# A change to a kernel

A Trainium2 kernel in Tile. Each change is traced through the code before it is run; then its result is given, and at the end why.

## The kernel

This version passes the check below.

~~~python
from contextlib import ExitStack
import concourse.bass as bass
import concourse.tile as tile
from concourse import mybir
from concourse.masks import make_identity
from concourse._compat import with_exitstack
FP = mybir.dt.float32
BF = mybir.dt.bfloat16
I32 = mybir.dt.int32
AF = mybir.ActivationFunctionType
OP = mybir.AluOpType
AX = mybir.AxisListType
NEG = -1.0e30
EPS = 1.0e-5
LEAD = 40
@with_exitstack
def kernel_body(
    ctx: ExitStack,
    tc: tile.TileContext,
    x: bass.AP,
    adj: bass.AP,
    w0: bass.AP,
    a0: bass.AP,
    w1: bass.AP,
    a1: bass.AP,
    w2: bass.AP,
    a2: bass.AP,
    mlp1_w: bass.AP,
    mlp1_b: bass.AP,
    mlp2_w: bass.AP,
    mlp2_b: bass.AP,
    w_fc: bass.AP,
    a_fc: bass.AP,
    w_hand: bass.AP,
    a_hand: bass.AP,
    out: bass.AP,
):
    nc = tc.nc
    B, N, F = x.shape
    P = 128
    NT = N // P
    KF = F // P
    H = mlp1_w.shape[1]
    KH = H // P
    NH = a2.shape[0]
    D = F // NH
    const = ctx.enter_context(tc.tile_pool(name="const", bufs=1))
    work = ctx.enter_context(tc.tile_pool(name="work", bufs=2))
    psum = ctx.enter_context(tc.tile_pool(name="psum", bufs=1, space=bass.MemoryType.PSUM))
    def bank_tr():
        return psum.tile([P, NT, P], FP, tag="tr", name="tr", bufs=3)
    def bank_mm():
        return psum.tile([P, N], FP, tag="mm", name="mm", bufs=2)
    def bank_av():
        return psum.tile([P, N], FP, tag="av", name="av", bufs=3)
    ident = const.tile([P, P], FP, name="ident")
    make_identity(nc, ident)
    neg_half = const.tile([P, NT], FP, name="neg_half")
    nc.vector.memset(neg_half, -0.5)
    minus1 = const.tile([P, 1], FP, name="minus1")
    nc.vector.memset(minus1, -1.0)
    def load_x(b):
        t = work.tile([P, NT, F], FP, tag="x", name="x", bufs=4)
        nc.sync.dma_start(t, x[b].rearrange("(t p) f -> p t f", p=P))
        return t
    xts = {0: load_x(0), 1: load_x(1)}
    adj_sb = work.tile([P, NT, N], I32, tag="u", name="adj", bufs=3)
    nc.sync.dma_start(adj_sb, adj.rearrange("(t p) j -> p t j", p=P))
    m_pos = const.tile([P, NT, N], BF, name="m_pos")
    nc.vector.tensor_scalar(m_pos, adj_sb, 0.0, NEG, op0=OP.is_le, op1=OP.mult)
    m_nz = const.tile([P, NT, N], BF, name="m_nz")
    nc.vector.tensor_scalar(m_nz, adj_sb, 0.0, NEG, op0=OP.is_equal, op1=OP.mult)
    m_self = const.tile([P, NT, N], BF, name="m_self")
    nc.gpsimd.affine_select(
        out=m_self, in_=m_pos, pattern=[[P, NT], [-1, N]], base=0, channel_multiplier=1,
        compare_op=OP.not_equal, fill=0.0,
    )
    row_nz = const.tile([P, NT], FP, name="row_nz")
    nc.vector.tensor_reduce(row_nz, m_nz, AX.X, OP.max)
    nc.vector.tensor_scalar(row_nz, row_nz, -0.5, None, op0=OP.is_gt)
    def load_w(w, name, extra):
        kt, cols = w.shape[0] // P, w.shape[1]
        t = const.tile([P, kt, cols + extra], FP, name=name)
        nc.sync.dma_start(t[:, :, :cols], w.rearrange("(k p) f -> p k f", p=P))
        return t
    def project(dst, wt, a_cols, cols):
        kt, ft, n = wt.shape[1], cols // P, dst.shape[2]
        for k in range(kt):
            p = bank_tr()
            for f in range(ft):
                nc.tensor.transpose(p[:, f, :], wt[:, k, f * P:(f + 1) * P], ident)
            wT = work.tile([P, NT, P], FP, tag="e", name="wT", bufs=4)
            nc.scalar.copy(wT[:, :ft, :], p[:, :ft, :])
            q = bank_mm()
            for f in range(ft):
                nc.tensor.matmul(q[:, :n], wT[:, f, :], a_cols[:, f, :], start=(f == 0), stop=(f == ft - 1))
            nc.vector.tensor_copy(dst[:, k, :], q[:, :n])
    def load_a(a, name):
        ft = a.shape[0] // (2 * P)
        t = const.tile([P, ft, 2], FP, name=name)
        for s in range(2):
            nc.sync.dma_start(
                t[:, :, s:s + 1],
                a[s * ft * P:(s + 1) * ft * P, :].rearrange("(t p) o -> p t o", p=P),
            )
        return t
    W0 = load_w(w0, "W0", 2)
    project(W0[:, :, F:], W0, load_a(a0, "A0"), F)
    W1 = load_w(w1, "W1", 2)
    project(W1[:, :, F:], W1, load_a(a1, "A1"), F)
    W2 = load_w(w2, "W2", 2 * NH)
    A2 = const.tile([P, KF, 2 * NH], FP, name="A2")
    nc.vector.memset(A2, 0.0)
    for h in range(NH):
        t, r = divmod(h * D, P)
        for s in range(2):
            nc.sync.dma_start(
                A2[r:r + D, t, s * NH + h:s * NH + h + 1],
                a2[h:h + 1, s * D:(s + 1) * D].rearrange("o d -> d o"),
            )
    project(W2[:, :, F:], W2, A2, F)
    WM1 = load_w(mlp1_w, "WM1", 0)
    WFC = load_w(w_fc, "WFC", 2)
    project(WFC[:, :, H:], WFC, load_a(a_fc, "AFC"), H)
    WM2 = load_w(mlp2_w, "WM2", 0)
    WHA = load_w(w_hand, "WHA", 2)
    project(WHA[:, :, F:], WHA, load_a(a_hand, "AHA"), F)
    b1 = const.tile([P, KH], FP, name="b1")
    b2 = const.tile([P, KF], FP, name="b2")
    with nc.allow_non_contiguous_dma(reason="bias vectors onto partitions"):
        nc.sync.dma_start(b1, mlp1_b.rearrange("(t p) -> p t", p=P))
        nc.sync.dma_start(b2, mlp2_b.rearrange("(t p) -> p t", p=P))
    def small(shape, name):
        return work.tile([P] + shape, FP, tag=name, name=name, bufs=4)
    def norm_t(xt):
        st = small([NT, 6], "st")
        mv = small([NT, 2], "mv")
        for t in range(NT):
            nc.vector.bn_stats(st[:, t, :], xt[:, t, :])
            nc.vector.bn_aggr(mv[:, t, :], st[:, t, :])
        ve = small([NT], "ve")
        nc.gpsimd.tensor_scalar_add(ve, mv[:, :, 1], EPS)
        rs = small([NT], "rs")
        nc.gpsimd.tensor_tensor(rs, ve, neg_half, OP.pow)
        yield
        xn = work.tile([P, NT, F], FP, tag="xn", name="xn")
        for t in range(NT):
            nc.vector.tensor_scalar(
                xn[:, t, :], xt[:, t, :], mv[:, t, 0:1], rs[:, t:t + 1], op0=OP.subtract, op1=OP.mult
            )
        hT = work.tile([P, KF, N], FP, tag="hT", name="hT")
        for k in range(KF):
            p = bank_tr()
            for t in range(NT):
                nc.tensor.transpose(p[:, t, :], xn[:, t, k * P:(k + 1) * P], ident)
            nc.scalar.activation(hT[:, k, :], p.rearrange("p t i -> p (t i)"), AF.Relu)
        yield
        return hT
    def linear(inT, w, cols):
        kt = inT.shape[1]
        hs = work.tile([P, NT, cols], FP, tag="hs", name="hs")
        for t in range(NT):
            n = min(cols, N)
            p = bank_mm()
            for k in range(kt):
                nc.tensor.matmul(
                    p[:, :n], inT[:, k, t * P:(t + 1) * P], w[:, k, :n], start=(k == 0), stop=(k == kt - 1)
                )
            if t % 2 == 0:
                nc.scalar.copy(hs[:, t, :n], p[:, :n])
            else:
                nc.vector.tensor_copy(hs[:, t, :n], p[:, :n])
            yield
        if cols > N:
            r = cols - N
            p = bank_mm()
            for t in range(NT):
                for k in range(kt):
                    nc.tensor.matmul(
                        p[:, t * r:(t + 1) * r], inT[:, k, t * P:(t + 1) * P], w[:, k, N:],
                        start=(k == 0), stop=(k == kt - 1),
                    )
            nc.vector.tensor_copy(hs[:, :, N:], p[:, :NT * r].rearrange("p (t r) -> p t r", r=r))
        return hs
    def linear_t(inT, w, bias, name):
        kt, ft = inT.shape[1], w.shape[2] // P
        o = work.tile([P, ft, N], FP, tag=name, name=name, bufs=2)
        for f in range(ft):
            p = bank_mm()
            for k in range(kt):
                nc.tensor.matmul(p, w[:, k, f * P:(f + 1) * P], inT[:, k, :], start=(k == 0), stop=(k == kt - 1))
            nc.scalar.activation(o[:, f, :], p, AF.Relu, bias=bias[:, f:f + 1])
            yield
        return o
    def attention(hs, i_col, j_col, alpha, mask):
        s_i = hs[:, :, i_col]
        p = bank_tr()
        for t in range(NT):
            nc.tensor.transpose(p[:, t, :], hs[:, t, j_col:j_col + 1].to_broadcast([P, P]), ident)
        sj = work.tile([P, N], FP, tag="sj", name="sj", bufs=3)
        nc.scalar.copy(sj, p.rearrange("p t i -> p (t i)"))
        yield
        asi = small([NT], "asi")
        nc.vector.tensor_scalar_mul(asi, s_i, alpha)
        nz = small([NT], "nz")
        nm = small([NT], "nm")
        if mask is None:
            mx = small([1], "mx1")
            nc.vector.tensor_reduce(mx, sj, AX.X, OP.max)
            nc.vector.tensor_scalar(nz, s_i, mx, -1.0, op0=OP.add, op1=OP.mult)
            rows = [sj] * NT
        else:
            u = work.tile([P, NT, N], FP, tag="u", name="u", bufs=3)
            for t in range(NT):
                nc.gpsimd.tensor_add(u[:, t, :], sj, mask[:, t, :])
            mx = small([NT], "mx")
            nc.vector.tensor_reduce(mx, u, AX.X, OP.max)
            nc.vector.scalar_tensor_tensor(nz, mx, -1.0, s_i, op0=OP.mult, op1=OP.subtract)
            rows = [u[:, t, :] for t in range(NT)]
        nc.vector.scalar_tensor_tensor(nm, nz, alpha, nz, op0=OP.mult, op1=OP.min)
        yield
        w = work.tile([P, NT, N], FP, tag="w", name="w")
        den = small([NT], "den")
        for t in range(NT):
            e = work.tile([P, N], FP, tag="e", name="e", bufs=4)
            nc.scalar.activation(e, rows[t], AF.Identity, bias=asi[:, t:t + 1], scale=alpha)
            nc.vector.scalar_tensor_tensor(e, rows[t], hs[:, t, i_col:i_col + 1], e, op0=OP.add, op1=OP.max)
            nc.scalar.activation(w[:, t, :], e, AF.Exp, bias=nm[:, t:t + 1], accum_out=den[:, t:t + 1])
            if t % 2:
                yield
        rden = small([NT], "rden")
        nc.vector.reciprocal(rden, den)
        wT = work.tile([P, NT, N], FP, tag="wT", name="wT")
        for j in range(NT):
            p = bank_tr()
            for t in range(NT):
                nc.tensor.transpose(p[:, t, :], w[:, t, j * P:(j + 1) * P], ident)
            src = p.rearrange("p t i -> p (t i)")
            if j % 2 == 0:
                nc.vector.tensor_copy(wT[:, j, :], src)
            else:
                nc.scalar.copy(wT[:, j, :], src)
            if j % 2:
                yield
        return wT, rden
    def aggregate(p, wT, hs, t, c0, c1):
        for j in range(NT):
            nc.tensor.matmul(
                p, wT[:, j, t * P:(t + 1) * P], hs[:, j, c0:c1], start=(j == 0), stop=(j == NT - 1)
            )
    def ytile():
        return work.tile([P, N], FP, tag="y", name="y", bufs=8)
    def etile():
        return work.tile([P, N], FP, tag="el", name="el", bufs=4)
    def elu_plus1(y, twice):
        q = etile()
        nc.vector.tensor_scalar_min(q, y, 0.0)
        nc.scalar.activation(q, q, AF.Exp)
        if twice:
            nc.scalar.activation(q, q, AF.Exp, bias=minus1)
        nc.vector.scalar_tensor_tensor(y, y, 0.0, q, op0=OP.max, op1=OP.add)
    TP = N // F
    def averages(wT, rden, hs, t0):
        p = bank_av()
        for i in range(TP):
            aggregate(p[:, i * F:(i + 1) * F], wT, hs, t0 + i, 0, F)
        y = ytile()
        for i in range(TP):
            s = rden[:, t0 + i:t0 + i + 1]
            nc.vector.tensor_scalar_mul(y[:, i * F:(i + 1) * F], p[:, i * F:(i + 1) * F], s)
        return y
    def rows_of(xt, t0):
        return xt[:, t0:t0 + TP, :].rearrange("p t f -> p (t f)")
    def layer0(xt):
        hs = yield from linear((yield from norm_t(xt)), W0, F + 2)
        wT, rden = yield from attention(hs, F, F + 1, 0.2, m_self)
        for t0 in range(0, NT, TP):
            y = averages(wT, rden, hs, t0)
            elu_plus1(y, False)
            xr = rows_of(xt, t0)
            nc.vector.scalar_tensor_tensor(xr, y, -1.0, xr, op0=OP.add, op1=OP.add)
            yield
    def layer1(xt):
        hs = yield from linear((yield from norm_t(xt)), W1, F + 2)
        wT, rden = yield from attention(hs, F, F + 1, 0.01, m_nz)
        for t0 in range(0, NT, TP):
            y = averages(wT, rden, hs, t0)
            xr = rows_of(xt, t0)
            nc.vector.scalar_tensor_tensor(xr, y, 0.0, xr, op0=OP.max, op1=OP.add)
            yield
    def layer2(xt):
        hs = yield from linear((yield from norm_t(xt)), W2, F + 2 * NH)
        ys = [ytile() for _ in range(0, NT, TP)]
        for h in range(NH):
            wT, rden = yield from attention(hs, F + h, F + NH + h, 0.2, m_nz)
            rz = small([NT], "rz")
            nc.vector.tensor_mul(rz, rden, row_nz)
            p = bank_av()
            for t in range(NT):
                aggregate(p[:, t * D:(t + 1) * D], wT, hs, t, h * D, (h + 1) * D)
            for i, y in enumerate(ys):
                t0 = i * TP
                nc.vector.tensor_mul(
                    y.rearrange("p (t f) -> p t f", f=F)[:, :, h * D:(h + 1) * D],
                    p[:, t0 * D:(t0 + TP) * D].rearrange("p (t d) -> p t d", d=D),
                    rz[:, t0:t0 + TP].unsqueeze(2).to_broadcast([P, TP, D]),
                )
            yield
        for i, y in enumerate(ys):
            elu_plus1(y, False)
            xr = rows_of(xt, i * TP)
            nc.vector.scalar_tensor_tensor(xr, y, -1.0, xr, op0=OP.add, op1=OP.add)
            yield
    def layer3(xt):
        oT = yield from linear_t((yield from norm_t(xt)), WM1, b1, "oT")
        hs = yield from linear(oT, WFC, H + 2)
        wT, rden = yield from attention(hs, H, H + 1, 0.2, None)
        ys = []
        for t in range(NT):
            p = bank_av()
            aggregate(p, wT, hs, t, 0, H)
            y = ytile()
            nc.vector.tensor_scalar_mul(y, p, rden[:, t:t + 1])
            elu_plus1(y, True)
            ys.append(y)
            yield
        for f in range(KH):
            p = bank_tr()
            for t in range(NT):
                nc.tensor.transpose(p[:, t, :], ys[t][:, f * P:(f + 1) * P], ident)
            nc.vector.scalar_tensor_tensor(
                oT[:, f, :], p.rearrange("p t i -> p (t i)"), -1.0, oT[:, f, :], op0=OP.add, op1=OP.add
            )
        yield
        rT = yield from linear_t(oT, WM2, b2, "rT")
        hs = yield from linear(rT, WHA, F + 2)
        wT, rden = yield from attention(hs, F, F + 1, 0.2, m_pos)
        for t0 in range(0, NT, TP):
            y = averages(wT, rden, hs, t0)
            elu_plus1(y, True)
            p = bank_tr()
            pf = p.rearrange("p t i -> p (t i)")
            for i in range(TP):
                for k in range(KF):
                    nc.tensor.transpose(
                        p[:, i * KF + k, :], rT[:, k, (t0 + i) * P:(t0 + i + 1) * P], ident
                    )
            nc.vector.scalar_tensor_tensor(y, pf, -1.0, y, op0=OP.add, op1=OP.add)
            xr = rows_of(xt, t0)
            nc.vector.scalar_tensor_tensor(xr, y, 0.0, xr, op0=OP.max, op1=OP.add)
            yield
    def batch(b):
        xt = xts.pop(b)
        if b + 2 < B:
            xts[b + 2] = load_x(b + 2)
        for layer in (layer0, layer1, layer2, layer3):
            yield from layer(xt)
        nc.sync.dma_start(out[b].rearrange("(t p) f -> p t f", p=P), xt)
    def stream(first):
        for b in range(first, B, 2):
            yield from batch(b)
    lead, trail = stream(0), stream(1)
    for _ in range(LEAD):
        next(lead)
    live = [lead, trail]
    while live:
        for g in list(live):
            if next(g, live) is live:
                live.remove(g)
_INS = [
    "x", "adj", "L0_gnn_W", "L0_gnn_a", "L1_gnn_W", "L1_gnn_a", "L2_gnn_W", "L2_gnn_a",
    "L3_gnn_mlp1_w", "L3_gnn_mlp1_b", "L3_gnn_mlp2_w", "L3_gnn_mlp2_b",
    "L3_gnn_W_fc", "L3_gnn_a_fc", "L3_gnn_W_hand", "L3_gnn_a_hand",
]
def kernel(**inputs):
    import numpy as _np
    import concourse.bacc as _bacc
    from concourse.bass_utils import run_bass_kernel_spmd as _run
    nc = _bacc.Bacc("TRN2", target_bir_lowering=False, num_devices=1)
    arrays, args = {}, []
    for name in _INS:
        a = _np.ascontiguousarray(inputs[name])
        arrays[f"in_{name}_dram"] = a
        args.append(
            nc.dram_tensor(f"in_{name}_dram", a.shape, mybir.dt.from_np(a.dtype), kind="ExternalInput").ap()
        )
    args.append(nc.dram_tensor("out_0_dram", arrays["in_x_dram"].shape, FP, kind="ExternalOutput").ap())
    with tile.TileContext(nc) as tc:
        kernel_body(tc, *args)
    r = _run(nc, [arrays], core_ids=[0])
    return r.results[0]["out_0_dram"]
~~~

## The check

Each version is built for the chip and then run in the instruction-level simulator with its race detector on. The run must end, and the outputs must be finite and agree with the reference within bounds. A version can fail by a data race, a semaphore race, a deadlock, NaN or inf, wrong values, a read of memory that it has not written, or a refusal by the build. The simulator fills memory that was never written with NaN and refuses most reads of bytes that still belong to an earlier tile. Tile gives a tile its slot at its first write; tiles of one tag take their slots in the order in which the code first writes them, while other ready work may be reordered; a deadlock over slots is found when the kernel is built.

## Change 1, to the kernel above

~~~diff
--- before.py
+++ after.py
@@ -10,9 +10,10 @@
 AF = mybir.ActivationFunctionType
 OP = mybir.AluOpType
 AX = mybir.AxisListType
-NEG = -1.0e30
+NEG = -(2.0 ** 100)
 EPS = 1.0e-5
-LEAD = 40
+NS = 3
+LEAD = 27
 @with_exitstack
 def kernel_body(
     ctx: ExitStack,
@@ -48,11 +49,11 @@
     work = ctx.enter_context(tc.tile_pool(name="work", bufs=2))
     psum = ctx.enter_context(tc.tile_pool(name="psum", bufs=1, space=bass.MemoryType.PSUM))
     def bank_tr():
-        return psum.tile([P, NT, P], FP, tag="tr", name="tr", bufs=3)
+        return psum.tile([P, NT, P], FP, tag="tr", name="tr", bufs=4)
     def bank_mm():
         return psum.tile([P, N], FP, tag="mm", name="mm", bufs=2)
     def bank_av():
-        return psum.tile([P, N], FP, tag="av", name="av", bufs=3)
+        return psum.tile([P, N], FP, tag="av", name="av", bufs=2)
     ident = const.tile([P, P], FP, name="ident")
     make_identity(nc, ident)
     neg_half = const.tile([P, NT], FP, name="neg_half")
@@ -60,11 +61,11 @@
     minus1 = const.tile([P, 1], FP, name="minus1")
     nc.vector.memset(minus1, -1.0)
     def load_x(b):
-        t = work.tile([P, NT, F], FP, tag="x", name="x", bufs=4)
+        t = work.tile([P, NT, F], FP, tag="x", name="x", bufs=5)
         nc.sync.dma_start(t, x[b].rearrange("(t p) f -> p t f", p=P))
         return t
-    xts = {0: load_x(0), 1: load_x(1)}
-    adj_sb = work.tile([P, NT, N], I32, tag="u", name="adj", bufs=3)
+    xts = {b: load_x(b) for b in range(NS)}
+    adj_sb = work.tile([P, NT, N], I32, tag="u", name="adj", bufs=4)
     nc.sync.dma_start(adj_sb, adj.rearrange("(t p) j -> p t j", p=P))
     m_pos = const.tile([P, NT, N], BF, name="m_pos")
     nc.vector.tensor_scalar(m_pos, adj_sb, 0.0, NEG, op0=OP.is_le, op1=OP.mult)
@@ -158,7 +159,7 @@
         return hT
     def linear(inT, w, cols):
         kt = inT.shape[1]
-        hs = work.tile([P, NT, cols], FP, tag="hs", name="hs")
+        hs = work.tile([P, NT, cols], FP, tag="hs", name="hs", bufs=NS)
         for t in range(NT):
             n = min(cols, N)
             p = bank_mm()
@@ -192,7 +193,7 @@
             nc.scalar.activation(o[:, f, :], p, AF.Relu, bias=bias[:, f:f + 1])
             yield
         return o
-    def attention(hs, i_col, j_col, alpha, mask):
+    def logits(hs, i_col, j_col, alpha, mask):
         s_i = hs[:, :, i_col]
         p = bank_tr()
         for t in range(NT):
@@ -209,8 +210,9 @@
             nc.vector.tensor_reduce(mx, sj, AX.X, OP.max)
             nc.vector.tensor_scalar(nz, s_i, mx, -1.0, op0=OP.add, op1=OP.mult)
             rows = [sj] * NT
+            u = work.tile([P, NT, N], FP, tag="u", name="w", bufs=4)
         else:
-            u = work.tile([P, NT, N], FP, tag="u", name="u", bufs=3)
+            u = work.tile([P, NT, N], FP, tag="u", name="u", bufs=4)
             for t in range(NT):
                 nc.gpsimd.tensor_add(u[:, t, :], sj, mask[:, t, :])
             mx = small([NT], "mx")
@@ -219,7 +221,8 @@
             rows = [u[:, t, :] for t in range(NT)]
         nc.vector.scalar_tensor_tensor(nm, nz, alpha, nz, op0=OP.mult, op1=OP.min)
         yield
-        w = work.tile([P, NT, N], FP, tag="w", name="w")
+        return rows, u, asi, nm
+    def weights(hs, i_col, alpha, rows, w, asi, nm):
         den = small([NT], "den")
         for t in range(NT):
             e = work.tile([P, N], FP, tag="e", name="e", bufs=4)
@@ -243,6 +246,9 @@
             if j % 2:
                 yield
         return wT, rden
+    def attention(hs, i_col, j_col, alpha, mask):
+        lg = yield from logits(hs, i_col, j_col, alpha, mask)
+        return (yield from weights(hs, i_col, alpha, *lg))
     def aggregate(p, wT, hs, t, c0, c1):
         for j in range(NT):
             nc.tensor.matmul(
@@ -251,7 +257,7 @@
     def ytile():
         return work.tile([P, N], FP, tag="y", name="y", bufs=8)
     def etile():
-        return work.tile([P, N], FP, tag="el", name="el", bufs=4)
+        return work.tile([P, N], FP, tag="el", name="el", bufs=3)
     def elu_plus1(y, twice):
         q = etile()
         nc.vector.tensor_scalar_min(q, y, 0.0)
@@ -291,8 +297,12 @@
     def layer2(xt):
         hs = yield from linear((yield from norm_t(xt)), W2, F + 2 * NH)
         ys = [ytile() for _ in range(0, NT, TP)]
+        ahead = yield from logits(hs, F, F + NH, 0.2, m_nz)
         for h in range(NH):
-            wT, rden = yield from attention(hs, F + h, F + NH + h, 0.2, m_nz)
+            lg = ahead
+            if h + 1 < NH:
+                ahead = yield from logits(hs, F + h + 1, F + NH + h + 1, 0.2, m_nz)
+            wT, rden = yield from weights(hs, F + h, 0.2, *lg)
             rz = small([NT], "rz")
             nc.vector.tensor_mul(rz, rden, row_nz)
             p = bank_av()
@@ -351,18 +361,21 @@
             yield
     def batch(b):
         xt = xts.pop(b)
-        if b + 2 < B:
-            xts[b + 2] = load_x(b + 2)
         for layer in (layer0, layer1, layer2, layer3):
+            if layer is layer3 and b + NS < B:
+                xts[b + NS] = load_x(b + NS)
             yield from layer(xt)
         nc.sync.dma_start(out[b].rearrange("(t p) f -> p t f", p=P), xt)
     def stream(first):
-        for b in range(first, B, 2):
+        for b in range(first, B, NS):
             yield from batch(b)
-    lead, trail = stream(0), stream(1)
-    for _ in range(LEAD):
-        next(lead)
-    live = [lead, trail]
+    live = []
+    for i in range(NS):
+        live.append(stream(i))
+        if i + 1 < NS:
+            for _ in range(LEAD):
+                for g in live:
+                    next(g)
     while live:
         for g in list(live):
             if next(g, live) is live:
~~~

### Trace

**Step 1. Hunks in order.**
- `NEG` becomes -(2^100), `NS = 3`, `LEAD = 27`: mask values and stream stagger.
- PSUM: `tr` 3 to 4 banks, `av` 3 to 2, `mm` stays 2.
- `x` 4 to 5 slots; three initial loads; `u` 3 to 4 slots, the adj tile included.
- `hs` 2 to `NS` slots.
- `attention` splits into `logits` and `weights`. Tag `w` disappears: exp output goes into the `u` tile. For `mask is None` a fresh `u` tile is created.
- `el` 4 to 3 slots.
- `layer2` computes the next head's logits ahead.
- `batch` loads `b + NS` at layer3; three streams with staggered starts.

**Step 2. Shapes.** The input sizes are not printed. `aggregate(p, wT, hs, t, 0, H)` into a [P, N] tile, copied whole to `y`, gives H = N. One bank holds 512 fp32, so N = 512, F = 256, NT = 4, TP = 2, KF = 2, KH = 4 is the demanding reading. NH is at least 2, since `A2[r:r + D, ...]` needs D <= 128; 4 is used below, then 2.

**Step 3. PSUM.** 4 + 2 + 2 = 8 tiles of 2 KiB, exactly the eight banks the Trainium skill's PSUM page gives.

**Step 4. SBUF, bytes per partition.**
- Const: ident 512; three masks 12288; W0, W1, WHA 2064 each, padded to 2080, 3 x 2080 = 6240; W2 2112; A2 64; WM1 4096; WFC 8224; WM2 4096; nine small tiles padded to 32 bytes, 288. Sum 37920.
- Work: x 20480; u 32768; e 8192; xn 8192; hT 8192; hs 3 x 8224 = 24672; oT 16384; rT 8192; sj 6144; wT 16384; y 16384; el 6144; smalls 384 + 11 x 128 = 1792. Sum 173920.
- Total 211840. The Trainium skill's SBUF page gives about 208 KiB usable. The margin is about 1,000 bytes. The net growth is 4096 + 8192 + 8224 - 16384 - 2048 = 2080, so it fits, narrowly.

**Step 5. Does the new mask constant change a fully masked row?** -(2^100) is exact in bf16 and fp32. Adding an ordinary `sj` leaves it unchanged. Then `nz` = 2^100, `nm` = alpha * 2^100, and `e` = -alpha * 2^100; scaling by a power of two is exact, so the exponent argument is 0 and the row is uniform. In a mixed row, exp receives a hugely negative argument and gives 0. No infinity arises.

**Step 6. In-place weights.** For each t, Identity reads `rows[t]` into `e`, then `scalar_tensor_tensor` reads `rows[t]`, then Exp reads `e` and writes `w[:, t, :]`, the same bytes as `rows[t]`. Both readers precede the write in code, and Exp also needs the finished `e`. The max reduction over `u` came earlier. With `mask is None`, rows are `sj`, and the fresh `u` tile is first written by Exp over all four t before any transpose reads it. No unwritten read appears.

**Step 7. Segments.** Yields: layer0 14, layer1 14, layer2 6 + 2 + (7 + 7 + 7 + 5) + 2 = 36, layer3 35; total 99. Stream positions are 54, 27, 0 when all run, then advance together; after wrap, s0 at k has s2 at 45 + k and s1 at 72 + k. None of the `next(g)` calls in the LEAD loop can exhaust a stream.

**Step 8. Slots of `u`.** Live segments: 7-11, 21-25, layer2 35-41, 37-48, 44-55, 51-60, then 76-79 and 92-96. Worst meeting: one stream at 51-52 with two tiles, one at 78-79 with one, one at 24-25 with one: four, equal to `bufs=4`. After wrap, s2 at 52, s1 at 79, s0 at 7 also gives four. With NH = 2 the meeting 64, 37, 10 again gives four. No cycle starts here.

**Step 9. Slots of `hs` and `x`.** Each stream has one `hs` live, and its earlier one has all reads earlier in code; three slots suffice. For x, loads at segment 64 give at most five live: at load 4 these are 0 to 4; batch 0's output DMA precedes load 5. `xts.pop` finds each key, loaded one batch earlier.

**Step 10. Are two slots of `wT` too few for three streams?** Live segments include 24-27, 54-56, 78-83. With positions 81, 54, 27, s1 wants a third tile while s0 and s2 hold one each. s2's last reads are `averages` at segment 27, later in the same round; they need an `av` bank and a `y` slot, not `wT` or `tr`. So s2 releases and s1 proceeds.

**Step 11. The tighter case.** After wrap: s0 at 10 wants a third `wT`, s1 at 82, s2 at 55. s0's blocked transposes may hold two `tr` banks; s2's segment 55 needs two more in turn, and four exist. At the next round s0 may hold all four, but s1's segment 83 and s2's segment 56 only aggregate through `av`. `wT` is freed without `tr`. NH = 2 gives the same pattern at 10, 68, 41.

**Step 12. Remaining tags.** `oT` is live 66-87, shorter than the 27 gap. `rT` lives from 85 to 98. `hT` meets at most two at once. `y` peaks at 4 + 2 + 1 = 7 of 8. `sj` stays within three; `asi` and `nm` hold two per stream in layer2 and at most four overall. `el` and `xn` are written and consumed inside one segment. With `av` at two, each tile is drained by `tensor_scalar_mul` or `tensor_mul` in its own segment.

**Step 13. Look-ahead indices.** Head h + 1 uses columns F + h + 1 and F + NH + h + 1, guarded by `h + 1 < NH`; `lg = ahead` is taken before reassignment, and `weights` receives the matching i column.

**Step 14. Forecast.** No fault was found. The riskiest new access is Exp writing into the `u` tile still being read as `rows[t]`; it is closed by the preceding `scalar_tensor_tensor` producing `e`. The residual risks are the SBUF margin of about 1,000 bytes and the two-slot `wT` across three streams, which drains through `av`. A pass is expected.

Verdict before the run: it passes the check (chance of passing: 82 in 100).

### Result

The version passed the check.

## Why change 1 passed

A near version deadlocked:

~~~text
DeadlockException: Deadlock detected!
Tile x_483 (needed by I-484, InstDMACopy from kernel.py::65) is waiting for a slot of tag 'x' (without tag= or offset=, a tile's tag is its name) of pool 'work' (bufs=4); all of that tag's slots are held by x_254, x_73, x_75, x_77.
Tile u_1191 (needed by I-1192, InstTensorTensor from kernel.py::216) is waiting for a slot of tag 'u' (without tag= or offset=, a tile's tag is its name) of pool 'work' (bufs=2); all of that tag's slots are held by u_1160, u_931.
[cut]
~~~

From that version to this one (the hunks that bear on the fault; 3 others are left out):

~~~diff
--- before.py
+++ after.py
@@ -11,8 +11,8 @@
 OP = mybir.AluOpType
 AX = mybir.AxisListType
-NEG = -1.0e30
+NEG = -(2.0 ** 100)
 EPS = 1.0e-5
 NS = 3
-LEAD = 22
+LEAD = 27
 @with_exitstack
 def kernel_body(
@@ -62,9 +62,9 @@
     nc.vector.memset(minus1, -1.0)
     def load_x(b):
-        t = work.tile([P, NT, F], FP, tag="x", name="x", bufs=4)
+        t = work.tile([P, NT, F], FP, tag="x", name="x", bufs=5)
         nc.sync.dma_start(t, x[b].rearrange("(t p) f -> p t f", p=P))
         return t
     xts = {b: load_x(b) for b in range(NS)}
-    adj_sb = work.tile([P, NT, N], I32, tag="u", name="adj", bufs=2)
+    adj_sb = work.tile([P, NT, N], I32, tag="u", name="adj", bufs=4)
     nc.sync.dma_start(adj_sb, adj.rearrange("(t p) j -> p t j", p=P))
     m_pos = const.tile([P, NT, N], BF, name="m_pos")
@@ -211,6 +211,7 @@
             nc.vector.tensor_scalar(nz, s_i, mx, -1.0, op0=OP.add, op1=OP.mult)
             rows = [sj] * NT
+            u = work.tile([P, NT, N], FP, tag="u", name="w", bufs=4)
         else:
-            u = work.tile([P, NT, N], FP, tag="u", name="u", bufs=2)
+            u = work.tile([P, NT, N], FP, tag="u", name="u", bufs=4)
             for t in range(NT):
                 nc.gpsimd.tensor_add(u[:, t, :], sj, mask[:, t, :])
@@ -221,7 +222,6 @@
         nc.vector.scalar_tensor_tensor(nm, nz, alpha, nz, op0=OP.mult, op1=OP.min)
         yield
-        return rows, asi, nm
-    def weights(hs, i_col, alpha, rows, asi, nm):
-        w = work.tile([P, NT, N], FP, tag="w", name="w")
+        return rows, u, asi, nm
+    def weights(hs, i_col, alpha, rows, w, asi, nm):
         den = small([NT], "den")
         for t in range(NT):
@@ -362,7 +362,7 @@
     def batch(b):
         xt = xts.pop(b)
-        if b + NS < B:
-            xts[b + NS] = load_x(b + NS)
         for layer in (layer0, layer1, layer2, layer3):
+            if layer is layer3 and b + NS < B:
+                xts[b + NS] = load_x(b + NS)
             yield from layer(xt)
         nc.sync.dma_start(out[b].rearrange("(t p) f -> p t f", p=P), xt)
~~~

The likeliest break is slot supply for tag `u` with three streams. In layer2, `ahead` makes one stream hold two `u` tiles. With the shapes taken as N = 512, F = 256, NH = 4 (not printed), segments 78, 51 and 24 hold 1 + 2 + 1 = 4 tiles, which equals `bufs=4`. Reusing `u` as `w` keeps a tile until its transposes and pays for the extra slots by dropping tag `w`.

The near version had `bufs=2` for `u`, and the message shows `u_1191` waiting while `u_1160` and `u_931` hold both slots. It also loaded `b + NS` at batch start with four `x` slots: `x_483` waits while `x_73`, `x_75`, `x_77` and `x_254` hold them, likely the three initial loads and the first prefetch. A fifth `x` tile then needs the first batch to end. The passing version loads under `if layer is layer3` with `bufs=5`, so five live tiles fit.

The rule comes from the stated check and the message: a tile waits until a slot of its tag is free. The message is cut, so the exact closing edge, and which edit alone suffices, are not run. The deadlock was found at build, so nothing reached a chip.

The trace in hindsight. The forecast was right, by step 8 on `u` and step 9 on `x`; steps 10 and 11 cover the two-slot `wT`. Step 12 has one false count: "`oT` is live 66-87". Its last readers are the two `linear_t(oT, WM2, b2, "rT")` segments, 85 and 86, so it is live 66-86; the conclusion stands.

The recount agrees with 99 segments, 211840 bytes, a margin of about 1,000 bytes and the growth of 2080. These rest on guessed shapes in step 2, as do all meeting positions. The result settles, for the check only, that the real shapes fit and that neither `u` nor `wT` closes a cycle.

To carry over. When a change adds a stream or computes one head ahead, count the live tiles of each tag at the worst meeting of the streams.
